# A change to a kernel

A Trainium2 kernel in raw Bass. Each change is traced through the code before it is run; then its result is given, and at the end why.

## The inputs

From the reference program:

~~~python
kernel_name = 'mk_decoder_preln_d2_seqx_r8_749c0c'
~~~

The reference program's inputs, by name, type and shape:

~~~text
x: float32 [4, 256, 256]
ctx_2048: float32 [4, 256, 256]
mask_BxS2_ik0: int32 [4, 256]
L0_attn_Wq: float32 [256, 32, 64]
L0_attn_bq: float32 [32, 64]
L0_attn_Wk: float32 [256, 8, 64]
L0_attn_bk: float32 [8, 64]
L0_attn_Wv: float32 [256, 8, 64]
L0_attn_bv: float32 [8, 64]
L0_attn_Wo: float32 [32, 64, 256]
L0_attn_bo: float32 [256]
L0_attn_sinks: float32 [32]
L0_xattn_Wq: float32 [256, 256]
L0_xattn_bq: float32 [256]
L0_xattn_Wk: float32 [256, 256]
L0_xattn_bk: float32 [256]
L0_xattn_Wv: float32 [256, 256]
L0_xattn_bv: float32 [256]
L0_xattn_Wo: float32 [256, 256]
L0_xattn_bo: float32 [256]
L0_xattn_ln_gamma: float32 [256]
L0_xattn_ln_beta: float32 [256]
L0_xattn_residual_scale: float32 []
L0_ffn_router_weight: float32 [8, 256]
L0_ffn_gate_up_proj: float32 [8, 352, 256]
L0_ffn_down_proj: float32 [8, 256, 176]
L0_ffn_sh_gate_w: float32 [704, 256]
L0_ffn_sh_up_w: float32 [704, 256]
L0_ffn_sh_down_w: float32 [256, 704]
L0_ffn_shared_gate_w: float32 [1, 256]
L1_attn_wq: float32 [2048, 256]
L1_attn_bq: float32 [2048]
L1_attn_wk: float32 [2048, 256]
L1_attn_bk: float32 [2048]
L1_attn_wv: float32 [2048, 256]
L1_attn_bv: float32 [2048]
L1_attn_wo: float32 [256, 2048]
L1_attn_bo: float32 [256]
L1_attn_ln_g: float32 [256]
L1_attn_ln_b: float32 [256]
L1_xattn_Wh: float32 [2, 128, 128]
L1_xattn_wg_w: float32 [256, 256]
L1_xattn_wo_w: float32 [256, 256]
L1_xattn_gn_gamma: float32 [256]
L1_xattn_gn_beta: float32 [256]
L1_ffn_W_q: float32 [256, 128]
L1_ffn_keys: float32 [2, 64, 64]
L1_ffn_down_embed: float32 [512, 256]
L1_ffn_up_embed: float32 [512, 256]
L1_ffn_gate_w: float32 [256, 1024]
L1_ffn_up_w: float32 [256, 1024]
L1_ffn_down_w: float32 [1024, 256]
~~~

## The kernel

This version passes the check below. Parts that the changes do not touch are left out, as marked.

~~~python
from contextlib import ExitStack
import numpy as np
import concourse.bass as bass
import concourse.mybir as mybir
from concourse.alu_op_type import AluOpType as ALU
F32 = mybir.dt.float32
F32R = mybir.dt.float32r
BF16 = mybir.dt.bfloat16
U32 = mybir.dt.uint32
ACT = mybir.ActivationFunctionType
AX = mybir.AxisListType
P = 128
B, S, D = 4, 256, 256
T = B * S
NT = T // P
KD = D // P
NC = 512
# ... lines 18 to 44 left out
class Kernel:
# ... lines 46 to 58 left out
    def place(self, ctx, *groups, side=None):
        for group in groups:
            self.arrived[group] = self.nc.alloc_semaphore(name=group + "_arrived")
# ... lines 62 to 69 left out
    def wait(self, eng, group):
        eng.wait_ge(self.arrived[group], 16 * len(AHEAD[group]))
    def sb(self, ctx, name, shape, dt=F32):
        return ctx.enter_context(self.nc.sbuf_tensor("sb_" + name, shape, dt))
    def ps(self, ctx, name, n=NC):
        return ctx.enter_context(self.nc.psum_tensor(name, [P, n], F32))
    def sem(self, name):
        s = self.nc.alloc_semaphore(name=name)
        self.sems.append(s)
        return s
# ... lines 80 to 83 left out
def spread(column, *dims):
# ... lines 85 to 90 left out
def low_of(nc, out, x, high):
    return nc.vector.tensor_tensor(out, x, high, ALU.subtract)
# ... lines 93 to 129 left out
def inverse_root(nc, pool, k, done, rstd_ready, turn, eps=LN_EPS, halves=range(2)):
# ... lines 131 to 136 left out
def turn_rows(nc, pe, k, banks, xn_ready, base, turned):
    per = NC // P
    for h in range(NH2):
        for t in range(per):
            pe.wait_ge(xn_ready, base + h * per + t + 1)
            for d in range(KD):
                last = nc.tensor.transpose(banks[d * NH2 + h][:, t * P:(t + 1) * P],
                                           k.xn[:, h * per + t, d * P:(d + 1) * P], k.tile["ident"][:, :])
        last.then_inc(turned, 1)
def attention_0(nc, k, src):
    with ExitStack() as ctx:
        sb = lambda name, shape, dt=F32: k.sb(ctx, "a0_" + name, shape, dt)
# ... lines 149 to 152 left out
        ws = [parts(f"w{i}", [P, A0_NQ]) for i in range(2)]
# ... lines 154 to 173 left out
        PT = [k.xn[:, 2 * h:2 * h + 2, :].rearrange("p c q -> p (c q)") for h in range(A0_R)]
# ... lines 175 to 178 left out
        sem = lambda name: k.sem("a0_" + name)
# ... lines 180 to 182 left out
        proj, roped, summed, k_summed = sem("proj"), sem("roped"), sem("summed"), sem("k_summed")
# ... lines 184 to 189 left out
        w_high, w_split, wo_high, wo_split = sem("w_high"), sem("w_split"), sem("wo_high"), sem("wo_split")
# ... lines 191 to 248 left out
        def _(pool):
# ... lines 250 to 254 left out
            def w_low(G, par):
                low(w_high, G + 1, w[par][:, 0:A0_NQ], [g[:, :] for g in ws[par]], w_split)
# ... lines 257 to 270 left out
            def normalise(G, par, b, h):
                pool.wait_ge(rec_ready, G * (2 * NB) + (2 * b + h // 2 + 1))
                part = Pm[b % 2][:, h, :, 0:S]
# ... lines 274 to 318 left out
        def _(act):
# ... lines 320 to 339 left out
            def exps(G, b, h):
# ... lines 341 to 347 left out
                for qt in range(2):
                    out = nc.scalar.activation(Pm[b % 2][:, h, qt, 0:S + 1], nS[:, h, qt, 0:S + 1], ACT.Exp,
                                               bias=nm[b % 2][:, h, qt:qt + 1], scale=-1.0,
# ... lines 351 to 392 left out
        def _(dve):
# ... lines 394 to 401 left out
            def rope(n, tt, bias, even, free, free_at):
# ... lines 403 to 406 left out
                row = lambda tab: tab[:, :].rearrange("p (o s) -> p o s", o=1).to_broadcast([P, 2, S])
# ... lines 408 to 644 left out
def norm_and_turn(nc, k, ctx, tag, banks, eps=LN_EPS, split=False, whole=True):
    sem = lambda name: k.sem(f"{tag}_{name}")
# ... lines 647 to 658 left out
    def part(tile, j):
# ... lines 660 to 683 left out
def cross_attention_0(nc, k, src):
    with ExitStack() as ctx:
        sb = lambda name, shape, dt=F32: k.sb(ctx, "x0_" + name, shape, dt)
# ... lines 687 to 698 left out
        PT = [sb(f"PT{i}", [P, 2, 2, S]) for i in range(X0_RING)]
# ... lines 700 to 708 left out
        sem = lambda name: k.sem("x0_" + name)
# ... lines 710 to 719 left out
        stated, rooted, mid, summed = sem("stated"), sem("rooted"), sem("mid"), sem("summed")
# ... lines 721 to 747 left out
        def _(act):
            k.wait(act, "x0")
            for m in range(KD):
                for half in range(NH2):
                    act.wait_ge(keyed, 2 * m + half + 1)
                    nc.scalar.activation(kT[:, m, half * NC:(half + 1) * NC], front[2 * m + half], ACT.Identity,
                                         bias=cols[:, 2 + m:3 + m]).then_inc(k_out, 1)
            on_scalar(act)
            def queries_out(b):
# ... lines 757 to 761 left out
                for e in range(2):
                    for m in range(KD):
                        out = nc.scalar.activation(qz[b % 2][:, e, m, :], half_of(pc, m), ACT.Identity,
                                                   bias=qbias[:, e, m:m + 1], scale=hmask[:, e:e + 1])
# ... lines 766 to 795 left out
        def _(dve):
# ... lines 797 to 815 left out
            def clip(n):
                b = quad(n // 2)[0]
                dve.wait_ge(probs, n + 1)
                for kt in range(2):
                    part = PT[n % X0_RING][:, :, kt, :]
# ... lines 821 to 877 left out
        def _(pe):
# ... lines 879 to 915 left out
            def scores(Q):
# ... lines 917 to 921 left out
                for kt in range(2):
                    for r in range(X0_ROWS):
                        strip = slice(r * X0_SLOT, (r + 1) * X0_SLOT)
                        at = (r % 2) * NC + kt * S
# ... lines 926 to 1001 left out
WT = 3 * D
def experts_0(nc, k, src):
    with ExitStack() as ctx:
        sb = lambda name, shape, dt=F32: k.sb(ctx, "m0_" + name, shape, dt)
        rw, iota = k.tile["m0_rw"], k.tile["m0_iota"]
        lg = sb("lg", [P, NT, M0_E + 1])
        top = sb("top", [P, NT, 8])
        at = sb("at", [P, NT, 8], U32)
        atf = sb("atf", [P, NT, 2])
# ... lines 1011 to 1031 left out
        sem = lambda name: k.sem("m0_" + name)
# ... lines 1033 to 1046 left out
        PAIRS = (M0_TILES - 3) // 2
# ... lines 1048 to 1127 left out
        def _(dve):
# ... lines 1129 to 1134 left out
            def h_low(n, par):
                for h in range(2):
                    dve.wait_ge(h_high, 2 * n + h + 1)
                    half = slice(h * NC, (h + 1) * NC)
                    low_of(nc, hs[par][1][:, half], hT[h][:, :], hs[par][0][:, half]).then_inc(h_split, 1)
# ... lines 1140 to 1142 left out
            k.wait(dve, "m0")
# ... lines 1144 to 1147 left out
            for t in range(NT):
                nc.vector.max(top[:, t, :], lg[:, t, 0:M0_E]).then_inc(routed, 1)
            for t in range(NT):
                dve.wait_ge(routed, t + 1)
                nc.vector.max_index(at[:, t, :], top[:, t, :], lg[:, t, 0:M0_E]).then_inc(lg_ready, 1)
            dve.wait_ge(lg_ready, 1 + NT)
            nc.vector.tensor_tensor(gap[:, :, 0:1], top[:, :, 1:2], top[:, :, 0:1], ALU.subtract)
            nc.vector.tensor_scalar(gap[:, :, 1:2], lg[:, :, M0_E:M0_E + 1], -1.0, None, ALU.mult).then_inc(gates, 1)
            nc.vector.tensor_copy(atf[:, :, :], at[:, :, 0:2]).then_inc(comb_ready, 1)
# ... lines 1157 to 1162 left out
            nc.vector.tensor_scalar(eg[:, :, :], eg[:, :, :], 1.0, None, ALU.add).then_inc(comb_ready, 1)
            dve.wait_ge(comb_ready, 4)
            nc.vector.reciprocal(share[:, :, 0:2], eg[:, :, :]).then_inc(comb_ready, 1)
            dve.wait_ge(comb_ready, 5)
            nc.vector.tensor_scalar(eg[:, :, 0:1], eg[:, :, 0:1], 1.0, None, ALU.subtract).then_inc(comb_ready, 1)
            dve.wait_ge(comb_ready, 6)
            nc.vector.tensor_tensor(share[:, :, 2:3], eg[:, :, 0:1], share[:, :, 0:1], ALU.mult).then_inc(comb_ready, 1)
# ... lines 1170 to 1177 left out
            nc.vector.tensor_tensor(comb[:, :, 0:M0_E], hot[:, :, 0, :], hot[:, :, 1, :], ALU.add).then_inc(comb_ready, 1)
            def times_up(n, par):
                for h in range(2):
# ... lines 1181 to 1183 left out
                    nc.vector.tensor_tensor(hu[h][:, :], sg[h][:, :], pu[h][:, :], ALU.mult).then_inc(up_done, 1)
            def times_combine(n, par):
                dve.wait_ge(cw_in[par], arrivals(n, par, 0))
                for h in range(2):
# ... lines 1188 to 1190 left out
                    nc.vector.tensor_tensor(hT[h][:, :], hu[h][:, :], cw[par][:, h * NC:(h + 1) * NC],
                                            ALU.mult).then_inc(h_ready, 1)
# ... lines 1193 to 1201 left out
            for a in range(4):
                nc.vector.tensor_tensor(k.x[:, 2 * a:2 * a + 2, :], acc[a][:, :].rearrange("p (t n) -> p t n", t=2),
                                        k.x[:, 2 * a:2 * a + 2, :], ALU.add).then_inc(added, 1)
            dve.wait_ge(added, 4)
        @block.tensor
        def _(pe):
            k.wait(pe, "m0")
# ... lines 1209 to 1227 left out
            def down(n, par, last=False):
                pe.wait_ge(dn_split, n + 1)
                for h in range(2):
                    pe.wait_ge(h_split, 2 * n + h + 1)
                    for t in range(h * NT // 2, (h + 1) * NT // 2):
                        out = split_product(nc, acc[t // 2][:, (t % 2) * D:(t % 2 + 1) * D],
                                            [g[:, t * P:(t + 1) * P] for g in hs[par]], [g[:, :] for g in dns[par]],
                                            start=False, stop=last, skip_group_check=True)
                out.then_inc(down_done, 1)
# ... lines 1237 to 1264 left out
def attention_1(nc, k, src):
    with ExitStack() as ctx:
        sb = lambda name, shape, dt=F32: k.sb(ctx, "a1_" + name, shape, dt)
# ... lines 1268 to 1272 left out
        ws = [parts(f"w{i}", [P, 2 * KD * P]) for i in range(2)]
# ... lines 1274 to 1287 left out
        PT = [sb(f"PT{i}", [P, 3, P]) for i in range(2)]
# ... lines 1289 to 1297 left out
        sem = lambda name: k.sem("a1_" + name)
        gate = sem("gate")
        w_in, wo_in, wv_in = [sem("w_in0"), sem("w_in1")], [sem("wo_in0"), sem("wo_in1")], sem("wv_in")
        w_high, w_split, wo_high, wo_split, wv_high, wv_split = (sem("w_high"), sem("w_split"), sem("wo_high"),
# ... lines 1302 to 1318 left out
        def after(H, b, lag):
# ... lines 1320 to 1324 left out
        def exists(H, b, lag, first, drain):
            return not ((first and b < lag) or (drain and b >= lag))
# ... lines 1327 to 1330 left out
        def w_arrived(eng, H, par):
            if isinstance(H, int):
                assert H >= 2
                eng.wait_ge(w_in[par], 16 * (H // 2))
            else:
                eng.wait_ge(w_in[par], H * 8 - 8 * par)
        def wo_arrived(eng, H, par):
            if not isinstance(H, int):
                eng.wait_ge(wo_in[par], H * 8 + 8 * par)
            elif H >= 1:
                eng.wait_ge(wo_in[par], 16 * (H // 2) + 16 * par)
        CHUNKS = {1: {0: (0, 1), 1: (2, 3), 2: (4,), 3: (5,)},
                  0: {0: (0, 1), 1: (2, 3), 2: (6,), 3: (7,)}}
        def chunks(par, b, last, drain):
            return () if last or drain else CHUNKS[par][b]
# ... lines 1346 to 1363 left out
        def _(pool):
# ... lines 1365 to 1367 left out
            def low(counter, n, whole, part, done, by=1):
                pool.wait_ge(counter, n)
                nc.gpsimd.tensor_tensor(part[1][:, :], whole, part[0][:, :], ALU.subtract).then_inc(done, by)
            def w_low(X, par):
                low(w_high, X + 1, w[par][:, 0:2 * KD * P], ws[par], w_split)
            def wo_low(X, par):
                low(wo_high, X + 1, wo[par][:, 0:D], wos[par], wo_split)
            def project(X, par, cc=range(4)):
                for c in cc:
                    pool.wait_ge(roped, X * 4 + (c + 1))
                    dst, half = (qT, kT)[c // 2][par], c % 2
                    nc.gpsimd.tensor_tensor(dst[:, half * NC:(half + 1) * NC],
                                            t1[c % 2][:, :, :].rearrange("p b s -> p (b s)"),
                                            t2[c % 2][:, :, :].rearrange("p b s -> p (b s)"),
                                            ALU.add).then_inc(chunk, 1)
            def step(H, par, first=False, last=False, drain=False):
                if drain or last:
# ... lines 1385 to 1389 left out
                if more(H, 2):
                    w_low(H + 2, par)
                wo_low(H + 1, 1 - par)
            w_low(0, 0)
            low(wv_high, 2, wv[:, :], wvs, wv_split, 2)
            w_low(1, 1)
# ... lines 1396 to 1399 left out
        def _(act):
            def w_to_high(X, par):
                if isinstance(X, int) and X < 2:
                    k.wait(act, "a1")
                else:
                    w_arrived(act, X, par)
                    act.wait_ge(proj, (X - 2) * 6 + 4)
                high_of(nc, ws[par][0][:, :], w[par][:, 0:2 * KD * P]).then_inc(w_high, 1)
# ... lines 1408 to 1419 left out
            def swap(X, par, c):
                n, kind = c % 2, c // 2
                act.wait_ge(proj, filled(X, c))
                if not before(X, c, 2):
                    act.wait_ge(chunk, X * 4 + (c - 1))
                bias = w[par][:, A1_W - 2 + kind:A1_W - 1 + kind]
                lo, hi = slice(0, 64), slice(64, 128)
                for a, b in ((lo, hi), (hi, lo)):
                    out = nc.scalar.activation(t2[n][a, :, :].rearrange("p b s -> p (b s)"), pp[n][b, :], ACT.Identity,
                                               bias=bias[b])
                out.then_inc(swapped, 1)
            def step(H, par, first=False, last=False, drain=False):
                for b in range(A1_U if not drain else 1):
                    cc = chunks(par, b, last, drain)
                    if exists(H, b, 1, first, drain):
                        h, u, _ = after(H, b, 1)
# ... lines 1436 to 1438 left out
                    if not drain:
# ... lines 1440 to 1442 left out
                        nc.scalar.activation(Pm[b % 2][:, 0:P], nS[b % 2][:, 0:P], ACT.Exp,
                                             bias=nm[b % 2][:, 0:1], scale=-1.0, accum_out=den[b][:, 0:1])
                        nc.scalar.activation(Pm[b % 2][:, P:3 * P], nS[b % 2][:, P:3 * P], ACT.Exp,
                                             bias=nm[b % 2][:, 1:2], scale=-1.0, accum_out=den[b][:, 1:2])\
                            .then_inc(probs, 1)
                    if not drain and not last:
# ... lines 1449 to 1458 left out
                    if exists(H, b, 1, first, drain):
                        h, u, _ = after(H, b, 1)
# ... lines 1461 to 1468 left out
        def _(dve):
            for half in range(2):
                row_stats(nc, dve, k, k.x, ln, 0, half)
            k.wait(dve, "a1")
# ... lines 1473 to 1479 left out
            for i, j in enumerate((0, 2, 1, 3)):
                dve.wait_ge(x_high, i + 1)
                low_of(nc, part_of(k.xs[1], j), turn_banks[j][:, :], part_of(k.xs[0], j)).then_inc(xT_ready, 1)
            def base_tile(t):
                nc.vector.tensor_tensor(k.x[:, t, :], k.x[:, t, :], rows[:, 2, :], ALU.add).then_inc(based, 1)
                dve.wait_ge(based, NT + 2 * t + 1)
                nc.vector.tensor_tensor(k.x[:, t, :], k.x[:, t, :], hn[:, t, :], ALU.add).then_inc(based, 1)
            def rope(X, par, c):
                n, kind = c % 2, c // 2
                bias = w[par][:, A1_W - 2 + kind:A1_W - 1 + kind]
                dve.wait_ge(swapped, X * 4 + (c + 1))
                table = lambda i: cs[:, 2 * kind + i:2 * kind + i + 1, :].to_broadcast([P, 2, S])
                nc.vector.scalar_tensor_tensor(out=t1[n][:, :, :], in0=pp[n][:, :].rearrange("p (b s) -> p b s", b=2),
                                               scalar=bias, in1=table(0), op0=ALU.add, op1=ALU.mult)
                nc.vector.tensor_tensor(t2[n][:, :, :], t2[n][:, :, :], table(1), ALU.mult).then_inc(roped, 1)
            def maxima(H, b):
# ... lines 1496 to 1498 left out
                dve.sem_inc(gate, 1)
                nc.vector.tensor_tensor_reduce(nS[b % 2][:, 0:P], pS[b % 2][:, 0:P], cmask[:, 0:P], -1.0, 3.0e38,
                                               ALU.add, ALU.min, nm[b % 2][:, 0:1])
                nc.vector.tensor_tensor_reduce(nS[b % 2][:, P:3 * P], pS[b % 2][:, P:3 * P], cmask[:, P:3 * P], -1.0,
                                               3.0e38, ALU.add, ALU.min, nm[b % 2][:, 1:2]).then_inc(maxed, 1)
            def values(X, c):
                dve.wait_ge(proj, filled(X, c))
                n = c - 4
                if not (isinstance(X, int) and X < 2):
                    dve.wait_ge(weighed, (X * A1_U + (n - 3)) if c < 6 else (X * A1_U + (n - 7)))
                first = (X if c < 6 else X - 1) * P
                bias = bv[:, first:first + 2 * P] if isinstance(X, int) else bv[:, bass.ds(first, 2 * P)]
                nc.vector.tensor_tensor(v[:, :, 2 * n:2 * n + 2, :],
                                        pp[c % 2][:, :].rearrange("p (t h n) -> p h t n", t=2, h=2),
                                        bias.rearrange("p (h o n) -> p h o n", h=2, o=1).to_broadcast([P, 2, 2, P]),
                                        ALU.add).then_inc(v_ready, 1)
            def invert(H, u):
# ... lines 1516 to 1518 left out
                nc.vector.reciprocal(rec[u][:, :], den[u][:, :]).then_inc(rec_ready, 1)
            def add_y(H, u):
# ... lines 1521 to 1524 left out
                for c in range(2):
                    out = nc.vector.scalar_tensor_tensor(out=k.x[:, 2 * u + c, :], in0=pY[:, c * D:(c + 1) * D],
                                                         scalar=rec[u][:, c:c + 1], in1=k.x[:, 2 * u + c, :],
                                                         op0=ALU.mult, op1=ALU.add)
                out.then_inc(added, 1)
            def low_OT(H, u):
                dve.wait_ge(OT_high, H * A1_U + (u + 1))
                low_of(nc, OT[u % 2][1][:, :], pO[u % 2][:, 0:2 * P], OT[u % 2][0][:, :]).then_inc(OT_ready, 1)
            def step(H, par, first=False, last=False, drain=False):
                ready = []
                for b in range(A1_U if not drain else 2):
                    cc = chunks(par, b, last, drain)
                    if not drain:
                        maxima(H, b)
                    if exists(H, b, 2, first, drain):
                        h, u, _ = after(H, b, 2)
# ... lines 1541 to 1548 left out
                    if exists(H, b, 1, first, drain):
                        h, u, _ = after(H, b, 1)
                        invert(h, u)
                    if exists(H, b, 2, first, drain):
                        h, u, _ = after(H, b, 2)
# ... lines 1554 to 1565 left out
        def _(pe):
            k.wait(pe, "a1")
            turn_rows(nc, pe, k, turn_banks, xn_ready, 0, turned)
            def chunk_of(X, par, c):
                if c < 2:
                    if not before(X, c, 2):
                        pe.wait_ge(v_ready, X * 2 + (c - 1))
                else:
                    pe.wait_ge(roped, X * 4 + (c - 1 if c < 6 else c - 3))
                if c == 0:
                    pe.wait_ge(w_split, X + 1)
                if c == 4:
                    pe.wait_ge(wv_split, X + 2)
                if c < 4:
                    for d in range(KD):
                        off = ((c // 2) * KD + d) * P
                        out = split_product(nc, pp[c % 2][:, :], [g[:, off:off + P] for g in ws[par]],
# ... lines 1583 to 1629 left out
            def step(H, par, first=False, last=False, drain=False):
                for b in range(A1_U if not drain else 2):
                    cc = chunks(par, b, last, drain)
                    if not drain:
                        scores(H, par, b)
                    if exists(H, b, 1, first, drain):
                        h, u, _ = after(H, b, 1)
# ... lines 1637 to 1639 left out
                    if exists(H, b, 2, first, drain):
                        h, u, x = after(H, b, 2)
                        project_out(h, par ^ x, u)
                    if exists(H, b, 1, first, drain):
                        h, u, x = after(H, b, 1)
# ... lines 1645 to 1654 left out
def retention_1(nc, k, src):
    with ExitStack() as ctx:
        sb = lambda name, shape, dt=F32: k.sb(ctx, "x1_" + name, shape, dt)
# ... lines 1658 to 1670 left out
        sem = lambda name: k.sem("x1_" + name)
        on_vector, on_gpsimd, on_tensor, on_scalar, (ln, rstd_ready, _, _) = \
# ... lines 1673 to 1686 left out
        def _(act):
# ... lines 1688 to 1703 left out
            for g in range(4):
                move(12 + g, W[:, 2 * g:2 * g + 2, :], ACT.Relu)
# ... lines 1706 to 1714 left out
        def _(dve):
            on_vector(dve)
            k.wait(dve, "x1")
            for h in range(X1_H):
                dve.wait_ge(scored, h + 1)
                nc.vector.tensor_tensor(raw[:, h, :], bb[h][:, 0:3 * P], decay[:, h, :], ALU.mult).then_inc(raw_ready, 1)
                dve.wait_ge(raw_ready, 2 * h + 1)
                nc.vector.scalar_tensor_tensor(out=A[:, h, 0:3 * P], in0=raw[:, h, :], scalar=-1.0, in1=raw[:, h, :],
                                               op0=ALU.mult, op1=ALU.max).then_inc(raw_ready, 1)
# ... lines 1724 to 1726 left out
            for t in range(NT):
                nc.vector.tensor_tensor(Wg[:, t, :], W[:, t, :], rows[:, 0, :], ALU.mult).then_inc(shaped, 1)
                nc.vector.tensor_tensor(Wb[:, t, :], W[:, t, :], rows[:, 1, :], ALU.mult).then_inc(shaped, 1)
# ... lines 1730 to 1736 left out
            for g in range(4):
                dve.wait_ge(projected, g + 1)
                nc.vector.tensor_tensor(k.x[:, 2 * g:2 * g + 2, :], ba[g][:, :].rearrange("p (t n) -> p t n", t=2),
                                        k.x[:, 2 * g:2 * g + 2, :], ALU.add).then_inc(added, 1)
            dve.wait_ge(added, 4)
        @block.tensor
        def _(pe):
            k.wait(pe, "x1")
            k.wait(pe, "ctx")
# ... lines 1746 to 1808 left out
F1_GT, F1_ET = 1024 // P, 512 // P
F1_KEYS, F1_TOP, F1_E, F1_R = 64, 8, 512, 64
def memory_1(nc, k, src):
    with ExitStack() as ctx:
        sb = lambda name, shape, dt=F32: k.sb(ctx, "f1_" + name, shape, dt)
        wq, keys, iota = k.tile["f1_wq"], k.tile["f1_keys"], k.tile["f1_iota"]
        QI = sb("QI", [F1_R, T, 2])
        R = sb("R", [P, 2, NT, F1_KEYS])
        top = sb("top", [P, 2, NT, F1_TOP])
        at = sb("at", [P, 2, NT, F1_TOP], U32)
        atf = sb("atf", [P, 2, NT, F1_TOP])
# ... lines 1820 to 1839 stand in the diff
        parts = lambda name, shape: [sb(f"{name}_{part}", shape, F32R) for part in ("high", "low")]
        ws = [parts(f"w{i}", [P, WT]) for i in range(2)]
        wqs = parts("wq", [P, KD * P])
        hT = [sb(f"hT{h}", [P, NC]) for h in range(2)]
        hs = [parts(f"h{i}", [P, T]) for i in range(2)]
        pg = [k.ps(ctx, f"f1_pg{i}") for i in range(2)]
        pu = [k.ps(ctx, f"f1_pu{i}") for i in range(2)]
        acc = [k.ps(ctx, f"f1_acc{i}") for i in range(4)]
        sem = lambda name: k.sem("f1_" + name)
        on_vector, on_gpsimd, on_tensor, on_scalar, lows_on_vector, x_split = \
            norm_and_turn(nc, k, ctx, "f1", [pg[0], pg[1], pu[0], pu[1]], split=True, whole=False)
# ... lines 1851 to 1868 stand in the diff
        block = ctx.enter_context(nc.Block())
        @block.sync
        def _(sp):
            for n in range(3, TILES):
                sp.wait_ge(dn_split, n - 2)
                sp.dma_start(w[n % 3][:, :], src["f1_w"][n]).then_inc(w_in[n % 3], 16)
        @block.gpsimd
        def _(pool):
# ... lines 1877 to 1909 stand in the diff
                if n >= 3:
                    act.wait_ge(w_in[n % 3], 16 * (n // 3))
                if n >= 2:
                    act.wait_ge(gated, 2 * n - 2)
                high_of(nc, ws[n % 2][0][:, columns(n)], w[n % 3][:, columns(n)]).then_inc(w_high, 1)
            def down_to_high(n):
# ... lines 1916 to 1932 stand in the diff
            on_scalar(act)
            for s in range(2):
# ... lines 1935 to 1945 stand in the diff
                    i = 2 * n + h
                    act.wait_ge(gated, i + 1)
                    if i >= 2:
                        act.wait_ge(h_ready, i - 1)
                    nc.scalar.activation(sg[h][:, :], pg[h][:, :], ACT.Silu).then_inc(silu_done, 1)
                down_to_high(n)
# ... lines 1952 to 1964 stand in the diff
            k.wait(dve, "f1")
            done = [0]
            def link(ins, wait=True):
                done[0] += 1
                ins.then_inc(step_done, 1)
                if wait:
                    dve.wait_ge(step_done, done[0])
                return done[0]
            def w_low(n):
# ... lines 1974 to 1981 stand in the diff
                    dve.wait_ge(silu_done, i + 1)
                    if n >= 1:
                        dve.wait_ge(h_split, i - 1)
                    nc.vector.tensor_tensor(hT[h][:, :], sg[h][:, :], pu[h][:, :], ALU.mult).then_inc(h_ready, 1)
                dve.wait_ge(dn_high, n + 1)
                low_of(nc, ws[n % 2][1][:, DOWN], w[n % 3][:, DOWN], ws[n % 2][0][:, DOWN]).then_inc(dn_split, 1)
                between(1)
                for h in range(2):
                    dve.wait_ge(h_high, 2 * n + h + 1)
                    half = slice(h * NC, (h + 1) * NC)
                    low_of(nc, hs[n % 2][1][:, half], hT[h][:, :], hs[n % 2][0][:, half]).then_inc(h_split, 1)
                between(2)
            def top_keys(j):
                for a in range(2):
                    out = nc.vector.max(top[:, a, j, :], R[:, a, j, :])
                link(out)
                for a in range(2):
# ... lines 1999 to 2071 stand in the diff
            w_low(0)
            dve.wait_ge(routed, 1)
            for a in range(2):
                out = nc.vector.tensor_copy(R[:, a, :, :], acc[a][:, :].rearrange("p (t n) -> p t n", t=NT))
            out.then_inc(R_ready, 1)
            dve.wait_ge(R_ready, 1)
            for j in range(NT):
# ... lines 2079 to 2096 stand in the diff
                                        k.x[:, 2 * a:2 * a + 2, :], ALU.add).then_inc(added, 1)
            dve.wait_ge(added, 4)
        @block.tensor
        def _(pe):
            k.wait(pe, "f1")
            on_tensor(pe)
            pe.wait_ge(wq_split, 1)
            for s in range(2):
                for half in range(NH2):
                    pe.wait_ge(x_split, 2 * half + 2)
# ... lines 2107 to 2112 left out
            def gate_up(n):
                pe.wait_ge(w_split, n + 1)
                for h in range(2):
                    if n >= 1:
                        pe.wait_ge(h_ready, 2 * n + h - 1)
                    for bank, off in ((pg[h], 0), (pu[h], D)):
                        if off and n >= F1_GT:
                            continue
                        for d in range(KD):
                            out = split_product(nc, bank[:, :], [g[:, off + d * P:off + (d + 1) * P] for g in ws[n % 2]],
                                                [x[:, d, h * NC:(h + 1) * NC] for x in k.xs],
# ... lines 2124 to 2132 stand in the diff
                                                      PW[:, 4 * h + t, e * P:(e + 1) * P], k.tile["ident"][:, :])
                    out.then_inc(gated, 1)
            def down(n):
                for h in range(2):
                    if h == 0:
                        pe.wait_ge(dn_split, n + 1)
                    pe.wait_ge(h_split, 2 * n + h + 1)
                    for t in range(h * NT // 2, (h + 1) * NT // 2):
                        out = split_product(nc, acc[t // 2][:, (t % 2) * D:(t % 2 + 1) * D],
                                            [g[:, t * P:(t + 1) * P] for g in hs[n % 2]],
                                            [g[:, 2 * D:3 * D] for g in ws[n % 2]],
                                            start=False, stop=(n == TILES - 1), skip_group_check=True)
                out.then_inc(down_done, 1)
            pe.wait_ge(QI_ready, 4)
            for a in range(2):
                for j in range(NT):
                    rows_n = QI[:, a * NC + j * (P // 2):a * NC + (j + 1) * (P // 2), :].rearrange("r t s -> r (t s)")
                    out = nc.tensor.matmul(acc[a][:, j * F1_KEYS:(j + 1) * F1_KEYS], rows_n, keys[:, a, :],
# ... lines 2151 to 2157 left out
            for n in range(1, TILES):
                gate_up(n)
                down(n - 1)
            down(TILES - 1)
def program(nc, src, out):
    with ExitStack() as ctx:
# ... lines 2164 to 2166 left out
        k.place(first_layer, "a0", "x0", "m0", side="right")
        attention_0(nc, k, src)
        k.place(ctx, "a1", "x1", "f1")
# ... lines 2170 to 2177 left out
def layouts(a):
# ... lines 2179 to 2184 left out
    scale = A0_D ** -0.25
    c, s = (np.cos(ang) * scale).T, (np.sin(ang) * scale).T
# ... lines 2187 to 2189 left out
    far = np.abs(i[:, None] - i[None, :]) > A0_WIN
    out["a0_mask"] = np.where(far, MASKED, 0.0).astype(f).reshape(2, P, S).transpose(1, 0, 2).copy()
# ... lines 2192 to 2221 left out
    down = np.concatenate([a["L0_ffn_down_proj"].transpose(0, 2, 1).reshape(-1, D), a["L0_ffn_sh_down_w"].T])
# ... lines 2223 to 2225 left out
    out["m0_dn"] = np.concatenate([down, fill]).reshape(M0_TILES, P, D)
# ... lines 2227 to 2233 left out
    for scale in (P ** -0.5, 1.0):
        tabs += [np.concatenate([c, c]) * scale, np.concatenate([-s, s]) * scale]
# ... lines 2236 to 2252 left out
    ex = np.arange(S)[None, :] - np.arange(S)[:, None]
    dec = np.where(ex[None] <= 0, gam[:, None, None] ** ex[None], 0.0)
# ... lines 2255 to 2259 left out
    out["f1_iota"] = np.broadcast_to(np.arange(F1_E, dtype=f), (P, F1_E))
# ... lines 2261 to 2277 left out
~~~

## The check

Each version is built for the chip and then run in the instruction-level simulator with its race detector on. The run must end, and the outputs must be finite and agree with the reference within bounds. A version can fail by a data race, a semaphore race, a deadlock, NaN or inf, wrong values, a read of memory that it has not written, or a refusal by the build. The simulator fills memory that was never written with NaN and refuses most reads of bytes that still belong to an earlier tile.

## Change 1, to the kernel above

~~~diff
--- before.py
+++ after.py
@@ -1820,20 +1820,21 @@
         rank = sb("rank", [P, NT, F1_TOP, F1_TOP])
         best = sb("best", [P, NT, F1_TOP])
         place = sb("place", [P, NT, F1_TOP], U32)
-        row_col = sb("row_col", [P, 2, NT, F1_TOP], U32)
-        row_colf = sb("row_colf", [P, 2, NT, F1_TOP])
-        sel = sb("sel", [P, 2, NT, F1_TOP, F1_TOP])
-        key = sb("key", [P, 2, NT, F1_TOP])
-        expert = sb("expert", [P, NT, F1_TOP])
-        nexpert = sb("nexpert", [P, NT, F1_TOP])
-        ex = sb("ex", [P, NT, F1_TOP])
-        nex = sb("nex", [P, NT, F1_TOP])
-        tot = sb("tot", [P, NT, 2])
+        row = sb("row", [P, NT, F1_TOP], U32)
+        rowf = sb("rowf", [P, NT, F1_TOP])
+        pairs = sb("pairs", [P, NT, F1_TOP, F1_TOP])
+        in_row = sb("in_row", [P, NT, F1_TOP])
+        in_key = sb("in_key", [P, NT, F1_TOP])
+        below = sb("below", [P, NT, F1_TOP])
+        e_top = sb("e_top", [P, 2, NT, F1_TOP])
+        e_first = sb("e_first", [P, NT, F1_TOP])
+        e_second = sb("e_second", [P, NT, F1_KEYS])
+        row_w = sb("row_w", [P, NT, F1_TOP])
+        beyond = sb("beyond", [P, NT, F1_TOP])
+        tot = sb("tot", [P, NT, 3])
+        rank_of = sb("rank_of", [P, NT, F1_KEYS])
+        hit = sb("hit", [P, NT, F1_KEYS])
         PW = sb("PW", [P, NT, F1_E])
-        hotv = [sb(f"hotv{i}", [P, F1_E]) for i in range(3)]
-        hotp = [sb(f"hotp{i}", [P, F1_E]) for i in range(2)]
-        far = sb("far", [P, F1_E])
-        hota = [sb(f"hota{i}", [P, F1_E]) for i in range(3)]
         zeros = sb("zeros", [P, NC], BF16)
         w = [k.tile[f"f1_w{i}"] for i in range(3)]
         sg = [sb(f"sg{i}", [P, NC]) for i in range(2)]
@@ -1851,18 +1852,29 @@
         zero_set = sem("zero_set")
         w_in = [sem(f"w_in{i}") for i in range(3)]
         queried, QI_ready, routed, R_ready = sem("queried"), sem("QI_ready"), sem("routed"), sem("R_ready")
-        step_done, best_ready, ex_ready, mix_ready = sem("step_done"), sem("best_ready"), sem("ex_ready"), sem("mix_ready")
-        built, pool_step, pool_built = sem("built"), sem("pool_step"), sem("pool_built")
+        step_done, spreads_ready, ex_ready = sem("step_done"), sem("spreads_ready"), sem("ex_ready")
+        kept = sem("kept")
+        built, pool_built = sem("built"), sem("pool_built")
         wq_high, wq_split, w_high, w_split, h_high, h_split = (sem("wq_high"), sem("wq_split"), sem("w_high"),
                                                                sem("w_split"), sem("h_high"), sem("h_split"))
         dn_high, dn_split = sem("dn_high"), sem("dn_split")
-        far_ready, hot_ready, hot_used = sem("far_ready"), sem("hot_ready"), sem("hot_used")
         gated, silu_done, h_ready, down_done, added = (sem("gated"), sem("silu_done"), sem("h_ready"),
                                                        sem("down_done"), sem("added"))
         TILES = F1_GT + F1_ET
-        EXP_AT, ACT_SHARE = 1, 3
-        CUTS, SHARES = (0, 2, 4, 6), 6
-        DVE_TILES, POOL_TILES, ACT_TILES = (0, 1, 2, 3, 4), (7,), (5, 6)
+        EXP_AT = 1
+        PAIRS = NT // 2
+        POOL_PAIRS = (2, 3)
+        by_first = lambda x: x.rearrange("p t (a o) -> p t a o", o=1).to_broadcast([P, NT, F1_TOP, F1_TOP])
+        by_second = lambda x: x.rearrange("p t (o b) -> p t o b", o=1).to_broadcast([P, NT, F1_TOP, F1_TOP])
+        def grid(eng, part, pair):
+            n = 2
+            own = slice(2 * pair, 2 * pair + 2)
+            out = PW[:, own, :].rearrange("p t (a b) -> p t a b", a=F1_TOP)
+            along = lambda x: x[:, own, :].rearrange("p t (o b) -> p t o b", o=1).to_broadcast([P, n, F1_TOP, F1_KEYS])
+            down = lambda x: x[:, own, :].rearrange("p t (a o) -> p t a o", o=1).to_broadcast([P, n, F1_TOP, F1_KEYS])
+            if part == 0:
+                return eng.tensor_tensor(out, along(rank_of), down(below), ALU.is_gt)
+            return eng.tensor_tensor(out, out, along(e_second) if part == 1 else down(e_first), ALU.mult)
         def columns(n):
             return slice(0, 2 * D) if n < F1_GT else slice(0, D)
         DOWN = slice(2 * D, 3 * D)
@@ -1877,33 +1889,16 @@
             nc.gpsimd.memset(zeros[:, :], 0.0).then_inc(zero_set, 1)
             on_gpsimd(pool)
             k.wait(pool, "f1")
-            pool.wait_ge(mix_ready, 1)
-            def sum_of_scalars(i):
-                j, c = ACT_TILES[i // F1_TOP], i % F1_TOP
-                pool.wait_ge(hot_ready, i + 1)
-                if c == 0:
-                    nc.gpsimd.tensor_copy(PW[:, j, :], hota[i % 3][:, :]).then_inc(hot_used, 1)
-                else:
-                    pool.wait_ge(hot_used, i)
-                    nc.gpsimd.tensor_tensor(PW[:, j, :], PW[:, j, :], hota[i % 3][:, :], ALU.add).then_inc(hot_used, 1)
-            n = 0
-            of_scalar = 0
-            for j in POOL_TILES:
-                for c in range(F1_TOP):
-                    out = PW[:, j, :] if c == 0 else hotp[c % 2][:, :]
-                    nc.gpsimd.tensor_scalar(out, iota[:, :], expert[:, j, c:c + 1], ex[:, j, c:c + 1],
-                                            ALU.is_equal, ALU.mult).then_inc(pool_step, 1)
-                    n += 1
-                    if c:
-                        pool.wait_ge(pool_step, n)
-                        nc.gpsimd.tensor_tensor(PW[:, j, :], PW[:, j, :], hotp[c % 2][:, :], ALU.add)\
-                            .then_inc(pool_step, 1)
-                        n += 1
-                        pool.wait_ge(pool_step, n)
-                    for _ in range(len(ACT_TILES)):
-                        sum_of_scalars(of_scalar)
-                        of_scalar += 1
-            pool.sem_inc(pool_built, 1)
+            for n in range(1, TILES):
+                pool.wait_ge(w_high, n + 1)
+                nc.gpsimd.tensor_tensor(ws[n % 2][1][:, columns(n)], w[n % 3][:, columns(n)], ws[n % 2][0][:, columns(n)],
+                                        ALU.subtract).then_inc(w_split, 1)
+                if n in (6, 7):
+                    pair = POOL_PAIRS[n - 6]
+                    pool.wait_ge(kept, n - 5)
+                    for part in (1, 2):
+                        grid(nc.gpsimd, part, pair).then_inc(pool_built, 1)
+                        pool.wait_ge(pool_built, 2 * (n - 6) + part)
         @block.scalar
         def _(act):
             def w_to_high(n):
@@ -1916,17 +1911,6 @@
                 if n >= 2:
                     act.wait_ge(down_done, n - 1)
                 high_of(nc, ws[n % 2][0][:, DOWN], w[n % 3][:, DOWN]).then_inc(dn_high, 1)
-            def spread_on_scalar(i):
-                j, c = ACT_TILES[i // F1_TOP], i % F1_TOP
-                if i:
-                    act.wait_ge(hot_ready, i)
-                nc.scalar.activation(far[:, :], iota[:, :], ACT.Abs, bias=nexpert[:, j, c:c + 1])\
-                    .then_inc(far_ready, 1)
-                act.wait_ge(far_ready, i + 1)
-                if i >= 3:
-                    act.wait_ge(hot_used, i - 2)
-                nc.scalar.activation(hota[i % 3][:, :], far[:, :], ACT.Relu, bias=ex[:, j, c:c + 1],
-                                     scale=nex[:, j, c:c + 1]).then_inc(hot_ready, 1)
             k.wait(act, "f1")
             high_of(nc, wqs[0][:, :], wq[:, :, :].rearrange("p d n -> p (d n)")).then_inc(wq_high, 1)
             w_to_high(0)
@@ -1935,11 +1919,12 @@
                 for half in range(NH2):
                     act.wait_ge(queried, 2 * s + half + 1)
                     nc.scalar.copy(QI[:, half * NC:(half + 1) * NC, s], acc[2 * s + half][0:F1_R, :]).then_inc(QI_ready, 1)
-            spread = 0
             for n in range(TILES):
                 if n == EXP_AT:
-                    act.wait_ge(best_ready, 1)
-                    nc.scalar.activation(ex[:, :, :], ex[:, :, :], ACT.Exp).then_inc(ex_ready, 1)
+                    act.wait_ge(spreads_ready, 1)
+                    nc.scalar.activation(e_top[:, :, :, :], e_top[:, :, :, :], ACT.Exp)
+                    nc.scalar.activation(e_first[:, :, :], e_first[:, :, :], ACT.Exp)
+                    nc.scalar.activation(e_second[:, :, :], e_second[:, :, :], ACT.Exp).then_inc(ex_ready, 1)
                 if n + 1 < TILES:
                     w_to_high(n + 1)
                 for h in range(2):
@@ -1952,13 +1937,6 @@
                 for h in range(2):
                     act.wait_ge(h_ready, 2 * n + h + 1)
                     high_of(nc, hs[n % 2][0][:, h * NC:(h + 1) * NC], hT[h][:, :]).then_inc(h_high, 1)
-                if n > EXP_AT and n < F1_GT:
-                    if spread == 0:
-                        act.wait_ge(mix_ready, 1)
-                    for _ in range(ACT_SHARE):
-                        if spread < len(ACT_TILES) * F1_TOP:
-                            spread_on_scalar(spread)
-                            spread += 1
         @block.vector
         def _(dve):
             on_vector(dve)
@@ -1974,8 +1952,6 @@
                 dve.wait_ge(w_high, n + 1)
                 low_of(nc, ws[n % 2][1][:, columns(n)], w[n % 3][:, columns(n)], ws[n % 2][0][:, columns(n)]).then_inc(w_split, 1)
             def tile_of(n, between=lambda part: None):
-                if n + 1 < TILES:
-                    w_low(n + 1)
                 between(0)
                 for h in range(2):
                     i = 2 * n + h
@@ -1999,73 +1975,93 @@
                     out = nc.vector.max_index(at[:, a, j, :], top[:, a, j, :], R[:, a, j, :])
                 out.then_inc(step_done, 1)
                 done[0] += 1
-            by_first = lambda x: x[:, :, :].rearrange("p t (a o) -> p t a o", o=1).to_broadcast([P, NT, F1_TOP, F1_TOP])
-            by_second = lambda x: x[:, :, :].rearrange("p t (o b) -> p t o b", o=1).to_broadcast([P, NT, F1_TOP, F1_TOP])
+            step8 = lambda how, **one: iota[:, 0:F1_TOP].rearrange(how, **one).to_broadcast([P, NT, F1_TOP, F1_TOP])
+            first8 = step8("p (o n q) -> p o n q", o=1, q=1)
+            second8 = step8("p (o q n) -> p o q n", o=1, q=1)
+            def spreads():
+                dve.wait_ge(step_done, done[0])
+                link(nc.vector.tensor_copy(atf[:, :, :, :], at[:, :, :, :]), wait=False)
+                for a in range(2):
+                    nc.vector.tensor_tensor(e_top[:, a, :, :], top[:, a, :, :],
+                                            top[:, a, :, 0:1].to_broadcast([P, NT, F1_TOP]), ALU.subtract)
+                nc.vector.tensor_tensor(e_first[:, :, :], R[:, 0, :, 0:F1_TOP],
+                                        top[:, 0, :, 0:1].to_broadcast([P, NT, F1_TOP]), ALU.subtract)
+                nc.vector.tensor_tensor(e_second[:, :, :], R[:, 1, :, :],
+                                        top[:, 1, :, 0:1].to_broadcast([P, NT, F1_KEYS]), ALU.subtract).then_inc(spreads_ready, 1)
             def best_sums():
-                dve.wait_ge(step_done, done[0])
-                nc.vector.tensor_copy(atf[:, :, :, :], at[:, :, :, :])
                 link(nc.vector.tensor_tensor(rank[:, :, :, :], by_first(top[:, 0, :, :]), by_second(top[:, 1, :, :]), ALU.add))
                 flat = lambda j: rank[:, j, :, :].rearrange("p a b -> p (a b)")
                 for j in range(NT):
                     out = nc.vector.max(best[:, j, :], flat(j))
                 link(out)
-                nc.vector.tensor_tensor(ex[:, :, :], best[:, :, :], best[:, :, 0:1].to_broadcast([P, NT, F1_TOP]),
-                                        ALU.subtract).then_inc(best_ready, 1)
                 for j in range(NT):
                     out = nc.vector.max_index(place[:, j, :], best[:, j, :], flat(j))
                 link(out)
-            def experts_of():
-                nc.vector.tensor_scalar(row_col[:, 0, :, :], place[:, :, :], 3, None, ALU.logical_shift_right)
-                link(nc.vector.tensor_scalar(row_col[:, 1, :, :], place[:, :, :], 7, None, ALU.bitwise_and))
-                link(nc.vector.tensor_copy(row_colf[:, :, :, :], row_col[:, :, :, :]))
-                step8 = iota[:, 0:F1_TOP].rearrange("p (o q n) -> p o q n", o=1, q=1).to_broadcast([P, NT, F1_TOP, F1_TOP])
-                for a in range(2):
-                    out = nc.vector.tensor_tensor(sel[:, a, :, :, :], by_first(row_colf[:, a, :, :]), step8, ALU.is_equal)
-                link(out)
-                for a in range(2):
-                    out = nc.vector.tensor_tensor(sel[:, a, :, :, :], sel[:, a, :, :, :], by_second(atf[:, a, :, :]), ALU.mult)
-                link(out)
-                for a in range(2):
-                    out = nc.vector.tensor_reduce(key[:, a, :, :], sel[:, a, :, :, :], AX.X, ALU.add)
-                link(out)
-                link(nc.vector.scalar_tensor_tensor(out=expert[:, :, :], in0=key[:, 0, :, :], scalar=float(F1_KEYS),
-                                                    in1=key[:, 1, :, :], op0=ALU.mult, op1=ALU.add))
-                link(nc.vector.tensor_scalar(expert[:, :, :], expert[:, :, :], float(F1_E - 1), None, ALU.min))
-                link(nc.vector.tensor_scalar(nexpert[:, :, :], expert[:, :, :], -1.0, None, ALU.mult))
-            def mix():
+            def counts():
+                link(nc.vector.tensor_scalar(row[:, :, :], place[:, :, :], 3, None, ALU.logical_shift_right))
+                link(nc.vector.tensor_copy(rowf[:, :, :], row[:, :, :]))
+                link(nc.vector.tensor_tensor(pairs[:, :, :, :], by_second(rowf[:, :, :]), first8, ALU.is_equal))
+                link(nc.vector.tensor_reduce(in_row[:, :, :], pairs[:, :, :, :], AX.X, ALU.add))
+            def limits():
+                link(nc.vector.tensor_tensor(pairs[:, :, :, :], by_second(atf[:, 0, :, :]), first8, ALU.is_equal))
+                link(nc.vector.tensor_tensor(pairs[:, :, :, :], pairs[:, :, :, :], by_second(in_row[:, :, :]), ALU.mult))
+                link(nc.vector.tensor_reduce(in_key[:, :, :], pairs[:, :, :, :], AX.X, ALU.add))
+                link(nc.vector.tensor_scalar(below[:, :, :], in_key[:, :, :], -1.0, float(F1_TOP), ALU.mult, ALU.add))
+            def totals():
                 dve.wait_ge(ex_ready, 1)
-                link(nc.vector.tensor_reduce(tot[:, :, 0], ex[:, :, :], AX.X, ALU.add))
-                link(nc.vector.reciprocal(tot[:, :, 1], tot[:, :, 0]))
-                link(nc.vector.tensor_tensor(ex[:, :, :], ex[:, :, :], tot[:, :, 1:2].to_broadcast([P, NT, F1_TOP]),
-                                             ALU.mult))
-                nc.vector.tensor_scalar(nex[:, :, :], ex[:, :, :], -1.0, None, ALU.mult).then_inc(mix_ready, 1)
-                dve.wait_ge(mix_ready, 1)
-            summed = [0, 0]
-            def spread_weight(i):
-                j, c = DVE_TILES[i // F1_TOP], i % F1_TOP
-                if summed[0]:
-                    dve.wait_ge(step_done, summed[0])
-                link(nc.vector.tensor_scalar(hotv[i % 3][:, :], iota[:, :], expert[:, j, c:c + 1], ex[:, j, c:c + 1],
-                                             ALU.is_equal, ALU.mult), wait=False)
-            def add_weight(i, after):
-                j, c = DVE_TILES[i // F1_TOP], i % F1_TOP
-                dve.wait_ge(step_done, after)
-                if c:
-                    out = nc.vector.tensor_tensor(PW[:, j, :], PW[:, j, :], hotv[i % 3][:, :], ALU.add)
-                else:
-                    out = nc.vector.tensor_copy(PW[:, j, :], hotv[i % 3][:, :])
-                summed[:] = [summed[1], link(out, wait=False)]
-                if c == F1_TOP - 1:
-                    dve.wait_ge(step_done, done[0])
-                    dve.sem_inc(built, 1)
-            def spread_weights(first, last):
+                link(nc.vector.tensor_tensor(pairs[:, :, :, :], second8, by_first(in_row[:, :, :]), ALU.is_lt))
+                link(nc.vector.tensor_tensor(pairs[:, :, :, :], pairs[:, :, :, :], by_second(e_top[:, 1, :, :]), ALU.mult))
+                link(nc.vector.tensor_reduce(row_w[:, :, :], pairs[:, :, :, :], AX.X, ALU.add))
+                nc.vector.tensor_scalar(beyond[:, :, :], atf[:, 0, :, :], float(F1_E // F1_KEYS), None, ALU.is_ge)
+                link(nc.vector.tensor_tensor(row_w[:, :, :], row_w[:, :, :], e_top[:, 0, :, :], ALU.mult))
+                nc.vector.tensor_reduce(tot[:, :, 0], row_w[:, :, :], AX.X, ALU.add)
+                link(nc.vector.tensor_tensor(beyond[:, :, :], beyond[:, :, :], row_w[:, :, :], ALU.mult))
+                nc.vector.reciprocal(tot[:, :, 1], tot[:, :, 0])
+                link(nc.vector.tensor_reduce(tot[:, :, 2], beyond[:, :, :], AX.X, ALU.add))
+                nc.vector.tensor_tensor(tot[:, :, 2], tot[:, :, 2], tot[:, :, 1], ALU.mult)
+                link(nc.vector.tensor_tensor(e_first[:, :, :], e_first[:, :, :],
+                                             tot[:, :, 1:2].to_broadcast([P, NT, F1_TOP]), ALU.mult))
+            def ranks(first, last):
+                keys_row = iota[:, 0:F1_KEYS].rearrange("p (o n) -> p o n", o=1).to_broadcast([P, NT, F1_KEYS])
                 dve.wait_ge(step_done, done[0])
-                for i in range(first, last):
-                    spread_weight(i)
-                    if i > first:
-                        add_weight(i - 1, done[0] - 1)
-                if last > first:
-                    add_weight(last - 1, done[0])
+                for c in range(first, last):
+                    link(nc.vector.tensor_tensor(hit[:, :, :], keys_row, atf[:, 1, :, c:c + 1].to_broadcast([P, NT, F1_KEYS]),
+                                                 ALU.is_equal))
+                    if c == 0:
+                        link(nc.vector.tensor_scalar(rank_of[:, :, :], hit[:, :, :], float(F1_TOP), None, ALU.mult))
+                    else:
+                        link(nc.vector.scalar_tensor_tensor(out=rank_of[:, :, :], in0=hit[:, :, :], scalar=float(F1_TOP - c),
+                                                            in1=rank_of[:, :, :], op0=ALU.mult, op1=ALU.add))
+            def kept_for_pool():
+                for pair in POOL_PAIRS:
+                    grid(nc.vector, 0, pair).then_inc(kept, 1)
+            def expert_weights(pair):
+                for part in range(3):
+                    link(grid(nc.vector, part, pair))
+            def last_expert():
+                dve.wait_ge(step_done, done[0])
+                dve.wait_ge(pool_built, 2 * len(POOL_PAIRS))
+                last = PW[:, :, F1_E - 1:F1_E]
+                nc.vector.tensor_tensor(last, last, tot[:, :, 2:3], ALU.add).then_inc(built, 1)
+            def build(n, part):
+                if n == 1 and part == 1:
+                    best_sums()
+                if n == 2 and part == 0:
+                    counts()
+                if n == 2 and part == 1:
+                    limits()
+                if n == 3 and part < 2:
+                    ranks(2 * part, 2 * part + 2)
+                if n == 4 and part < 2:
+                    ranks(4 + 2 * part, 6 + 2 * part)
+                if n == 5 and part == 0:
+                    kept_for_pool()
+                if n == 5 and part == 1:
+                    totals()
+                if n in (6, 7) and part == 1:
+                    expert_weights(n - 6)
+                if n == 7 and part == 2:
+                    last_expert()
             dve.wait_ge(wq_high, 1)
             low_of(nc, wqs[1][:, :], wq[:, :, :].rearrange("p d n -> p (d n)"), wqs[0][:, :]).then_inc(wq_split, 1)
             lows_on_vector(dve)
@@ -2079,18 +2075,9 @@
                 top_keys(j)
                 if j == NT // 2 - 1:
                     tile_of(0)
-            best_sums()
-            tile_of(1)
-            experts_of()
-            mix()
-            WEIGHTS = len(DVE_TILES) * F1_TOP
-            at_part = lambda i: min(WEIGHTS, i * WEIGHTS // (SHARES * (F1_GT - 2)))
-            for n in range(2, TILES):
-                base = (n - 2) * SHARES
-                if n < F1_GT:
-                    tile_of(n, lambda part: spread_weights(at_part(base + CUTS[part]), at_part(base + CUTS[part + 1])))
-                else:
-                    tile_of(n)
+            spreads()
+            for n in range(1, TILES):
+                tile_of(n, lambda part: build(n, part))
             dve.wait_ge(down_done, TILES)
             for a in range(4):
                 nc.vector.tensor_tensor(k.x[:, 2 * a:2 * a + 2, :], acc[a][:, :].rearrange("p (t n) -> p t n", t=2),
@@ -2124,9 +2111,7 @@
                                                 start=(d == 0), stop=(d == KD - 1))
                     if n >= F1_GT:
                         if n == F1_GT and h == 0:
-                            pe.wait_ge(built, len(DVE_TILES))
-                            pe.wait_ge(hot_used, len(ACT_TILES) * F1_TOP)
-                            pe.wait_ge(pool_built, 1)
+                            pe.wait_ge(built, 1)
                         e = n - F1_GT
                         for t in range(4):
                             out = nc.tensor.transpose(pu[h][:, t * P:(t + 1) * P],
~~~

### Trace

1. The hunks in order.
   - Buffers: `row_col`, `sel`, `key`, `expert`, `ex`, `hotv`, `hotp`, `hota`, `far` go. `row`, `pairs`, `in_row`, `below`, `e_top`, `e_first`, `e_second`, `row_w`, `beyond`, `tot` (3 wide), `rank_of`, `hit` come.
   - Semaphores: `best_ready`, `mix_ready`, `pool_step`, `far_ready`, `hot_ready`, `hot_used` go; `spreads_ready`, `kept` come. `grid` is defined over `PW`.
   - GpSimd: the tile sums go. A loop n = 1..11 makes the low parts, increments `w_split`, and at n = 6, 7 runs two grid parts.
   - ScalarE: `spread_on_scalar` goes; three Exp calls run at n = 1.
   - VectorE: `tile_of` loses `w_low(n + 1)`; new work hangs on `build(n, part)`.
   - TensorE: one wait, `built` ≥ 1, before the first transposes.

2. Space. Removed are eight 2 KiB hot buffers (16 KiB per partition) and two-plane `sel` (4 KiB). Added are `pairs`, `e_second`, `rank_of` and `hit` at 2 KiB each, plus small ones. The total shrinks.

3. Are the removed waits paired? `hot_used`, `mix_ready` and `best_ready` lose both their waiters and their increments. `built` now gets one increment, from `last_expert`, and TensorE waits for 1. No orphaned wait remains.

4. Operands of the grid. `PW[:, own, :]` splits 512 into 8 × 64; `along(rank_of)` is [P, 2, 8, 64] and `down(below)` is the same shape. GpSimd reads only SBUF here. The shapes agree.

5. Does GpSimd overwrite `ws[n % 2][1]` while TensorE still reads tile n-2? It waits `pool.wait_ge(w_high, n + 1)`, and ScalarE raised that after `act.wait_ge(gated, 2 * n - 2)`. For n = 2 this is 2, both halves of `gate_up(0)`; for n = 8 it is 14, through tile 6. TensorE is finished with the columns each time.

6. Does the DMA overwrite `w[n % 3]` before GpSimd has read it? For n = 3, SP waits `dn_split` ≥ 1, from VectorE in tile 0, read by VectorE. For n = 4 it waits 2: VectorE did tile 1's down part after `silu_done` 4, which follows `gated`, which follows `w_split` ≥ 2. GpSimd's read lies behind that chain if the count of `w_split` means what it says. That count is the next matter.

7. Who increments `w_split`? VectorE still runs `w_low(0)`, ending in `.then_inc(w_split, 1)`, and GpSimd increments it for n = 1 onward. TensorE's `gate_up(0)` waits `pe.wait_ge(w_split, n + 1)`, that is 1. Is GpSimd's first increment ordered after VectorE's?
   - VectorE: `wq_split`, `lows_on_vector(dve)`, then `w_low(0)`, which waits `w_high` ≥ 1.
   - TensorE queries wait `wq_split` and `x_split`; the printed VectorE order places `lows_on_vector(dve)` ahead of `w_low(0)`, and no query waits for `w_low(0)`.
   - ScalarE waits `queried` 1..4, copies to `QI`, then at loop n = 0 runs `w_to_high(1)`. For n = 1 neither `if n >= 3` nor `if n >= 2` holds, so it raises `w_high` to 2 with nothing from `w_low(0)` behind it.
   - GpSimd waits `w_high` ≥ 2, subtracts, increments `w_split`.

   So nothing printed places VectorE's increment before GpSimd's. If GpSimd is first, the count is 1 and TensorE reads `ws[0][1]`, which VectorE may not have finished. The architecture page of the Trainium skill says the engines run in parallel and synchronize only through semaphores. The wait for 1 can be met by either of two increments. Before the change all `w_split` increments came from VectorE, in its queue's order, so the count named its tile. The internals of `norm_and_turn` are left out; the conclusion does not use them.

8. VectorE's preparation. `spreads` waits `step_done`, and writes `e_top`, `e_first`, `e_second`; the last increments `spreads_ready`. ScalarE waits it at n = 1. Does ScalarE's wait lock with VectorE's tile 1? `spreads()` precedes `tile_of(1)`, and tile 0 ran inside the `top_keys` loop, so ScalarE's n = 0 work is available. The cycle is absent.

9. `best_sums` at (1, 1), `counts` at (2, 0), `limits` at (2, 1). Each dependent step follows a `link` with its wait. `first8` broadcasts a slot number along its third axis, so the reduce over X counts each row's picks. `below` = 8 minus the count; `rank_of` is 8 minus the second key's order, and zero for unpicked keys. `rank_of > below` holds for order c < count. The mask is right.

10. `totals` at (5, 1): `tot[:, :, 0]` is reduced, then the linked `beyond` product is waited for before `reciprocal`; the linked reduce of `tot[:, :, 2]` is waited for before `tot[:, :, 2] * tot[:, :, 1]`. On VectorE the chain is covered.

11. GpSimd's grid parts. At n = 6 it waits `pool.wait_ge(kept, n - 5)`, that is 1, then part 1 multiplies by `e_second` and part 2 by `down(e_first)`. `kept_for_pool()` runs at n = 5, part 0; `totals()`, which waits `ex_ready` and rewrites `e_first` by `tot[:, :, 1:2]`, runs at n = 5, part 1, later on VectorE. Is there another wait that covers it? `w_high` ≥ 7 comes from ScalarE at its loop n = 5, after `gated` 10 and before tile 5's SiLU, thus independent of `totals`. For n = 7, `w_high` ≥ 8 follows tile 5's `h_ready` 12, again ahead of part 1. So GpSimd's read of `e_first` is unordered with VectorE's write: a data race as well, and values would lack the division if the read came early.

12. `last_expert` waits `step_done` and `pool_built` ≥ 4, so the add to column 511 follows all grid writes, and `built` carries both to TensorE. GpSimd waits on `kept`, and VectorE reaches `last_expert` with GpSimd already past it; no circle forms, and GpSimd does not need `built`.

13. Weighing. Two faults stand: the two-engine `w_split` count at tile 0 and the unordered `e_first` at tiles 5 to 7. Both are missing orders on every schedule. The `w_split` wait comes many tiles earlier, and an increment by an engine other than the intended one can satisfy it, so the forecast is a semaphore race, with the data race on `e_first` the close alternative.

Verdict before the run: it fails with a semaphore race (chance of passing: 4 in 100).

### Result

The version failed with a semaphore race.

~~~text
SemaphoreRace: PE (I-10433) waits for semaphore $188 f1_w_split >= 1, which can be met by DVE (I-10052) (incremented it to 1) and also by Pool (I-9784) (incremented it to 2): on hardware the wait may pass after either.
~~~

## Trying a fix

Step 7 found it: on $188 `f1_w_split`, DVE's increment to 1 comes from `w_low(0)`, Pool's to 2 from its n = 1 pass, with no order between them. Pool must wait for DVE's. Step 11's unordered `e_first` needs `totals` ahead of `kept`.

~~~diff
--- before.py
+++ after.py
@@ -1890,4 +1890,5 @@
             on_gpsimd(pool)
             k.wait(pool, "f1")
+            pool.wait_ge(w_split, 1)
             for n in range(1, TILES):
                 pool.wait_ge(w_high, n + 1)
@@ -2056,7 +2057,7 @@
                     ranks(4 + 2 * part, 6 + 2 * part)
                 if n == 5 and part == 0:
+                    totals()
+                if n == 5 and part == 1:
                     kept_for_pool()
-                if n == 5 and part == 1:
-                    totals()
                 if n in (6, 7) and part == 1:
                     expert_weights(n - 6)
~~~

Pool's first increment now follows DVE's, so the wait for 1 always covers `w_low(0)`. The last `link` of `totals` waits before `kept` rises, so Pool reads the divided `e_first`, and `e_second` through `ex_ready`. Neither wait closes a circle: `w_low(0)` needs only `w_high` 1, and `totals` needs tile 1's Exp. No buffer is added. The remaining risk is a fault in left-out lines or in the values. Chance of passing: 88 in 100.

The patched version passed the check.

The run confirms both edits together; neither ran alone, so the swap for `e_first` rests on the code, and nothing was run on a chip. "needs only `w_high` 1" leaves out VectorE's queue: `wq_high` and `lows_on_vector(dve)` come first. The lines of the latter are left out, so that no circle closes there rests on the run. The patch cures both orders and keeps the change. GpSimd's tile 1 can no longer overlap `w_low(0)`, nor its grid parts `totals()`.

## Why change 1 failed

The rule is that a wait which increments of different engines can meet names no producer, unless each increment that the wait does not count is ordered after the wait or after the increments that it counts. It follows from the message, and from the skill's architecture page: engines run in parallel and synchronize only through semaphores. Before the change VectorE's one queue made every `w_split` increment, so the count named the tile.

For `e_first` the rule is that a signal such as `kept` covers only what its engine had finished or waited for before raising it. On a chip TensorE could read an unfinished low part; how often is not run.

The trace in hindsight. The forecast was right. Step 7 decided it, and it did not use the internals of the left-out `norm_and_turn`.

Step 2 is false: "eight 2 KiB hot buffers (16 KiB per partition)". There are nine (`hotv` 3, `hotp` 2, `far` 1, `hota` 3), 18 KiB; its conclusion stands.

Step 12's "with GpSimd already past it" is more than the code orders: at n = 7 GpSimd raises `w_split` before its wait on `kept`. Its conclusion stands, because VectorE raises `kept` twice at n = 5, ahead of `last_expert`.

Step 11's second fault follows from the code, but no run showed it.

To carry over. When a change moves part of a counted series of writes to another engine, check for every wait on that semaphore, the first tile's included, that each increment which the wait does not count is ordered after the wait or after the increments that it counts.
